# A change to a kernel

A Trainium2 kernel in raw Bass. Each change is traced through the code before it is run; then its result is given, and at the end why.

## The inputs

From the reference program:

~~~python
kernel_name = 'mk_xattn_ffn_d1_seqx_r4_0ca18f'
~~~

The reference program's inputs, by name, type and shape:

~~~text
x: float32 [16, 128, 1024]
ctx_4096: float32 [16, 128, 1024]
L0_xattn_Wq: float32 [512, 128]
L0_xattn_Wk: float32 [512, 128]
L0_xattn_Wv: float32 [512, 128]
L0_xattn_Wo: float32 [128, 512]
L0_xattn_bo: float32 [128]
L0_xattn_g: float32 [1, 128, 1]
L0_ffn_Wq: float32 [64, 1024]
L0_ffn_Wr: float32 [48, 64]
L0_ffn_aux_keys: float32 [256, 64]
L0_ffn_aux_values: float32 [256, 1024]
L0_ffn_Wvd: float32 [64, 1024]
L0_ffn_Wvu: float32 [1024, 64]
L0_ffn_Wu1: float32 [256, 1024]
L0_ffn_bu1: float32 [256]
L0_ffn_Wu2: float32 [1, 256]
L0_ffn_bu2: float32 [1]
L0_ffn_gate_w1: float32 []
L0_ffn_gate_bias: float32 []
L0_ffn_log_rel: float32 [256]
~~~

## The kernel

This version passes the check below. Parts that the changes do not touch are left out, as marked.

~~~python
import concourse.bass as bass
from concourse import mybir
from contextlib import ExitStack
F32 = mybir.dt.float32
F32R = mybir.dt.float32r
ALU = mybir.AluOpType
ACT = mybir.ActivationFunctionType
AX = mybir.AxisListType.X
P = 128
B = 16
C = 128
N = 1024
H, DH = 8, 64
HD = H * DH
T = HD // P
J = N // P
HALF = N // 2
PAIR = 2 * H
EARLY = 8
YB = 4
BY_VECTOR = 4
# ... lines 22 to 29 stand in the diff
BOT, RDIM, NSLOT, TOPK, VB = 64, 48, 256, 8, 64
UH = N // 4
UQ = UH + BOT
NEG = -3.0e38
TAU_LOW, TAU_HIGH, EARLY_EXIT = 0.5, 2.0, 0.05
def wait(engine, sem, value):
    if value > 0:
# ... lines 37 to 44 stand in the diff
    ctx = ExitStack()
    with ctx:
        def sb(name, shape, dt=F32, scope=ctx):
            return scope.enter_context(nc.sbuf_tensor(name, shape, dt))
        def sem(name):
            return ctx.enter_context(nc.semaphore(name))
        X = sb("x_all", [P, B, N])
        ident = sb("ident", [P, P])
        ones = sb("ones", [P, P])
        half_neg = sb("half_neg", [P, B])
        mv2 = sb("mv2", [P, B, 2])
        rstd2 = sb("rstd2", [P, B, 1])
        nb2 = sb("nb2", [P, B, 1])
        one_rstd2 = sb("one_rstd2", [P, B, 1])
        VV = sb("VV", [P, NSLOT // P, P])
# ... lines 60 to 66 stand in the diff
        xn = sb("xn", [P, N])
        bo_bc = sb("bo_bc", [P, C])
        g_in = sb("g_in", [P, 1])
        gs = sb("gs", [P, 1])
        qm = sb("qm", [P, PAIR])
        qsum = sb("qsum", [P, PAIR])
        qrec = sb("qrec", [P, 2, PAIR])
        nkm = sb("nkm", [P, T])
        ksum = sb("ksum", [P, 2, T])
        krec = sb("krec", [P, T])
        l2 = sb("l2", [P, J])
        rn = sb("rn", [P, J])
        st1 = sb("st1", [P, 12])
        st2 = sb("st2", [P, 12])
        mv1 = sb("mv1", [P, B, 2])
        osum = sb("osum", [P, 2])
        nm2 = sb("nm2", [P, 2])
        ssq = sb("ssq", [P, 1])
        ve = sb("ve", [P, 1])
        ve2 = sb("ve2", [P, 1])
        l2c = sb("l2c", [P, J])
        rstd = sb("rstd", [P, 1])
        nb = sb("nb", [P, 1])
        mr = sb("mr", [P, 1])
        mr2 = sb("mr2", [P, 1])
        att = ExitStack()
        ctx_in = sb("ctx_in", [P, N], scope=att)
        ctx_hi = sb("ctx_hi", [P, 2, N], F32R, att)
        ctx_lo = sb("ctx_lo", [P, 2, N], F32R, att)
        WkT = [sb(f"WkT{s}", [P, HD], F32R, att) for s in ("_hi", "_lo")]
        ek = sb("ek", [P, 2, N], scope=att)
        kt = sb("kt", [P, T, N], scope=att)
        xn_hi = sb("xn_hi", [P, 2, N], F32R, att)
        xn_lo = sb("xn_lo", [P, 2, N], F32R, att)
        WqT = [sb(f"WqT{s}", [P, HD], F32R, att) for s in ("_hi", "_lo")]
        ekT = sb("ekT", [P, T, QUAD, J * BLK], scope=att)
        ctxT = sb("ctxT", [P, 2, J, C], scope=att)
# ... lines 104 to 110 stand in the diff
        WoT_in = stage[:, 3 * HD:4 * HD].rearrange("p (t c) -> p t c", t=T)
        stage2 = X[:, B - 4:, :].rearrange("p b n -> p (b n)")
        valuesT = stage2[:, 0:2 * N].rearrange("p (j s) -> p j s", j=J)
        WvdT = stage2[:, 2 * N:2 * N + HD].rearrange("p (j d) -> p j d", j=J)
        keysT = stage2[0:BOT, 2 * N + HD:2 * N + HD + NSLOT]
        WrT = stage2[0:BOT, 3 * N:3 * N + RDIM]
        Wr_in = stage2[0:RDIM, 3 * N + 64:3 * N + 64 + BOT]
        rkT = stage2[0:RDIM, 3 * N + 256:3 * N + 256 + NSLOT]
        ffn = ExitStack()
        Wuq_in = sb("Wuq_in", [P, J, UQ], scope=ffn)
        WuqT = [sb(f"WuqT{s}", [P, J, UQ], F32R, ffn) for s in ("_hi", "_lo")]
        q_rows = sb("q_rows", [P, B, P], scope=ffn)
        hbuf = sb("hbuf", [P, 2, N], scope=ffn)
        bu1 = sb("bu1", [P, UH], scope=ffn)
        hT = [sb(f"hT{s}", [P, 2, J, C], F32R, ffn) for s in ("_hi", "_lo")]
        Wu2 = sb("Wu2", [P, UH], scope=ffn)
        units = sb("units", [P, 2, UH], scope=ffn)
        query = sb("query", [P, B, C], scope=ffn)
        WvuT_in = sb("WvuT_in", [P, N], scope=ffn)
        WvuT_hi = sb("WvuT_hi", [P, N], F32R, ffn)
        WvuT_lo = sb("WvuT_lo", [P, N], F32R, ffn)
        bu2 = sb("bu2", [P, 1], scope=ffn)
        gate_w = sb("gate_w", [P, 1], scope=ffn)
        gate_b = sb("gate_b", [P, 1], scope=ffn)
# ... lines 135 to 157 left out
        y_out = q_hd
        def ps(name, shape):
            return ctx.enter_context(nc.psum_tensor(name, shape, F32))
        q_slot = ps("q_slot", [P, N])
        k_slot = ps("k_slot", [P, N])
        turn = ps("turn", [P, N])
# ... lines 164 to 168 left out
        def unit_psum(b):
            return gm if b < EARLY else turn[:, b % 2 * HALF:(b % 2 + 1) * HALF]
# ... lines 171 to 173 left out
        w_psum = turn[:, 0:NSLOT]
        z_psum = turn[:, HALF:HALF + C]
# ... lines 176 to 183 left out
        def last_parts(b):
            return [slice(0, HALF), slice(HALF, N)] if b == B - 1 else [slice(0, N)]
# ... lines 186 to 220 left out
        x_norm = sem("x_norm")
        x_hi = sem("x_hi")
        x_split = sem("x_split")
        ctx_hi_done = sem("ctx_hi_done")
        ctx_lo_done = sem("ctx_lo_done")
        k_prod = sem("k_prod")
        k_max = sem("k_max")
        k_exp = sem("k_exp")
        k_T = sem("k_T")
        k_moved = [sem(f"k_moved{k}") for k in range(2)]
        k_moved_first = [sem(f"k_moved_first{k}") for k in range(2)]
        krec_done = sem("krec_done")
        g_prod = sem("g_prod")
        g_copied = sem("g_copied")
        m_prod = sem("m_prod")
        mt_copied = sem("mt_copied")
        mt_biased = sem("mt_biased")
        q_prod = sem("q_prod")
        q_max = sem("q_max")
        q_sub = sem("q_sub")
        q_exp = sem("q_exp")
        q_sum = sem("q_sum")
        q_rec = sem("q_rec")
# ... lines 244 to 252 stand in the diff
        ssq_done = sem("ssq_done")
        o_prod = sem("o_prod")
        o_copied = sem("o_copied")
        bo_halved = sem("bo_halved")
        l2_sum = sem("l2_sum")
        l2_clamped = sem("l2_clamped")
        rn_pow = sem("rn_pow")
        o_scaled = sem("o_scaled")
        o_T = sem("o_T")
        x1_done = sem("x1_done")
        stats2 = sem("stats2")
        mv2_done = sem("mv2_done")
        ve2_done = sem("ve2_done")
        rstd2_done = sem("rstd2_done")
        mr2_done = sem("mr2_done")
        one_rstd2_done = sem("one_rstd2_done")
        nb2_done = sem("nb2_done")
        wuq_hi = sem("wuq_hi")
        wuq_lo = sem("wuq_lo")
        query_ones = sem("query_ones")
        half3_done = sem("half3_done")
        varh_step = sem("varh_step")
        logv_done = sem("logv_done")
# ... lines 276 to 314 left out
        block = ctx.enter_context(nc.Block())
        PERIODS = B + 3
        TABLES, FFN_DMAS = 3, 5
        def has(b):
            return 0 <= b < B
        def moved(b):
            return MOVED * b - MOVED // 2 if b else 0
        @block.sync
        def _(sp):
            def load_ctx(b):
                wait(sp, ctx_hi_done, b)
                wait(sp, ctx_lo_done, b)
                sp.dma_start(ctx_in[:, :], ctx_rows[b]).then_inc(ctx_loaded, 16)
            def load_ctxT(b):
                wait(sp, g_prod, 2 * (b - 1))
                sp.dma_start(ctxT[:, b % 2, :, :], ctx_cols[b]).then_inc(ctxT_in[b % 2], 16)
            def load_x(b):
                sp.dma_start(X[:, b, :], x[b]).then_inc(x_in[b % 2], 16)
            def move_k(b, half):
                sp.wait_ge(k_T, 4 * b + 2 * half + 2)
                wait(sp, g_prod, 2 * (b - 1) + half + 1)
                for q in range(QUAD):
                    for a in range(QUAD // 2 if b == 0 else QUAD):
# ... lines 338 to 355 stand in the diff
                sp.dma_start(bu1[:, :], bu1_row.broadcast_to([P, UH])).then_inc(ffn_in, 16)
                sp.wait_ge(q_prod, 4 * B)
                sp.wait_ge(g_prod, 2 * B)
                sp.wait_ge(m_prod, B)
                for src, dst in ((Wu2_row.broadcast_to([P, UH]), Wu2[:, :]),
                                 (bu2_row.broadcast_to([P, 1]), bu2[:, :]),
                                 (gate_w_row.broadcast_to([P, 1]), gate_w[:, :]),
                                 (gate_b_row.broadcast_to([P, 1]), gate_b[:, :])):
                    sp.dma_start(dst, src).then_inc(ffn_in, 16)
                sp.dma_start(WvuT_in[:, :], WvuT_raw).then_inc(wvu_in, 16)
            sp.dma_start(WkT_in, WkT_raw).then_inc(k_weights_in, 16)
            load_ctx(0)
            load_x(0)
            sp.dma_start(WqT_in, WqT_raw).then_inc(q_weights_in, 16)
            sp.dma_start(Wv_in, Wv_rows).then_inc(head_weights_in, 16)
            sp.dma_start(WoT_in, WoT_rows).then_inc(head_weights_in, 16)
            load_ctxT(0)
            load_ctx(1)
            load_x(1)
            sp.dma_start(ident[:, :], identity).then_inc(ident_in, 16)
            sp.dma_start(bo_bc[:, :], bo_row.broadcast_to([P, C])).then_inc(side_in, 16)
            sp.dma_start(g_in[:, :], g_col).then_inc(side_in, 16)
            load_ctxT(1)
            for b in range(B + 1):
                if 2 <= b + 1 < B:
# ... lines 381 to 406 stand in the diff
            parts = 0
            for b in range(B - BY_VECTOR, B):
                for cols in last_parts(b):
                    parts += 1
                    sp.wait_ge(y_last, parts)
                    sp.dma_start(out[b][:, cols], y_out[:, b % YB, cols]).then_inc(out_stored[b % YB], 16)
            for k in range(YB):
                sp.wait_ge(out_stored[k], 16 * (B // YB + (k == YB - 1)))
        @block.tensor
        def _(pe):
            def product(dst, lhs, rhs):
                nc.tensor.matmul(dst, lhs[0], rhs[0], start=True, stop=False)
                nc.tensor.matmul(dst, lhs[1], rhs[0], start=False, stop=False)
                return nc.tensor.matmul(dst, lhs[0], rhs[1], start=False, stop=True)
            def k_tile(b, i):
                pe.wait_ge(ctx_lo_done, b + 1)
                wait(pe, k_exp, 4 * b + i - (4 * b + i <= 4))
                for n in range(2):
                    cols = slice(n * HALF, (n + 1) * HALF)
                    last = product(k_psum(b, i)[:, cols], [w[:, i * P:(i + 1) * P] for w in WkT],
                                   [ctx_hi[:, b % 2, cols], ctx_lo[:, b % 2, cols]])
                last.then_inc(k_prod, 1)
            def q_pair(b, i):
                pe.wait_ge(x_split, b + 1)
                wait(pe, q_sub, 4 * b + i)
                for n in range(2):
                    rows = slice((2 * i + n) * P, (2 * i + n + 1) * P)
                    last = product(q_slot[:, n * HALF:(n + 1) * HALF],
                                   [xn_hi[:, b % 2, rows], xn_lo[:, b % 2, rows]], [w[:, :] for w in WqT])
                last.then_inc(q_prod, 1)
            def q_turn(b, i):
                pe.wait_ge(q_mul, 4 * b + i + 1)
                for t in range(T):
                    for n in range(2):
                        last = nc.tensor.transpose(turn[:, (2 * t + n) * P:(2 * t + n + 1) * P],
                                                   qs_sb[:, i % 2, n * HALF + t * P:n * HALF + (t + 1) * P],
                                                   ident[:, :])
                last.then_inc(q_T, 1)
            def g_part(b, half, js):
                if js[0] == 0:
                    pe.wait_ge(k_moved[half], moved(b + 1))
                    if b == 0:
                        pe.wait_ge(k_moved_first[half], MOVED // 2)
                    if half == 0:
                        pe.wait_ge(ctxT_in[b % 2], 16 * (b // 2 + 1))
                        wait(pe, mt_copied, b)
                cols = slice(half * 2 * P, (half + 1) * 2 * P)
                for j in js:
                    last = nc.tensor.matmul(gm[:, cols], ctxT[:, b % 2, j, :], ekT[:, 2 * half:2 * half + 2, :, j * BLK:(j + 1) * BLK],
                                            start=(j == 0), stop=(j == J - 1))
                if js[-1] == J - 1:
                    last.then_inc(g_prod, 1)
            def m_product(b):
                pe.wait_ge(g_copied, b + 1)
                for h in range(H):
                    r = DH * (h % 2)
                    last = nc.tensor.matmul(gm[r:r + DH, (h // 2) * C:(h // 2 + 1) * C],
# ... lines 464 to 473 stand in the diff
                        pe.wait_ge(score_ready, 2)
# ... lines 475 to 497 stand in the diff
                for h in range(H):
                    r = DH * (h % 2)
                    last = nc.tensor.matmul(turn[:, place(h) * C:(place(h) + 1) * C], Wv_in[r:r + DH, h // 2, :],
                                            WoT_in[r:r + DH, h // 2, :], start=True, stop=True)
                last.then_inc(u_prod, 1)
            def value_products(s):
                pe.wait_ge(values_in, 16 * 2)
                for j in range(J):
                    last = nc.tensor.matmul(ob[:, s * VB:(s + 1) * VB], valuesT[:, j, s * P:(s + 1) * P],
                                            WvdT[:, j, :], start=(j == 0), stop=(j == J - 1))
                last.then_inc(vv_prod, 1)
            def router_product():
                pe.wait_ge(table_in, 16 * TABLES)
                nc.tensor.matmul(ob[0:RDIM, NSLOT:2 * NSLOT], WrT, keysT, start=True, stop=True).then_inc(rk_prod, 1)
            def score_product():
                pe.wait_ge(vv_copied, 1)
                pe.wait_ge(rk_copied, 1)
                nc.tensor.matmul(ob[0:BOT, 0:NSLOT], Wr_in, rkT, start=True, stop=True).then_inc(b1_prod, 1)
            def h_transpose(b, k):
                pe.wait_ge(h_done, b + 1)
                wait(pe, hT_hi_done, b - 1)
                wait(pe, hT_lo_done, b - 1)
                for j in range(J):
                    last = nc.tensor.transpose(slot[k][:, j * P:(j + 1) * P], hbuf[:, k, j * P:(j + 1) * P],
                                               ident[:, :])
                last.then_inc(h_T, 1)
            def hidden_products(b, k):
# ... lines 525 to 530 left out
                for j in range(J):
                    for n, (a, c) in enumerate(((0, 0), (1, 0), (0, 1))):
                        last = nc.tensor.matmul(dst[:, 0:UQ], hT[a][:, k, j, :], WuqT[c][:, j, :],
                                                start=(j == 0 and n == 0), stop=(j == J - 1 and n == 2))
                last.then_inc(units_prod, 1)
            def query_transpose(b, k):
                pe.wait_ge(rows_copied, max(b, EARLY - 1) + 1)
                wait(pe, query_done, b - 1)
                nc.tensor.transpose(query_psum(b), q_rows[:, b, :], ident[:, :]).then_inc(rows_T, 1)
# ... lines 540 to 559 left out
                        pe.wait_ge(x1_done, B)
                    if b < B - 1:
                        hidden_products(b, b % 2)
                if b > EARLY:
                    if b == EARLY + 1:
                        pe.wait_ge(units_biased, EARLY)
                        pe.wait_ge(o_copied, 2 * B)
                        pe.wait_ge(query_ones, 1)
                    if b == EARLY + 5:
                        pe.wait_ge(normv_step, 1)
                    for n in queries(b):
                        query_transpose(n, n % 2)
                if b == B - 2:
                    pe.wait_ge(log_rel_in, 16 * 2)
                    for n in range(2):
                        score(n)
                if b == B - 1:
                    hidden_products(b, b % 2)
                    pe.wait_ge(query_done, B - 2)
                    for n in range(2, 4):
                        score(n)
            used = []
            def take_turn(user, b, i=0):
                if used:
# ... lines 584 to 590 stand in the diff
                    used.append((x1_done, b + 1))
            pe.wait_ge(k_weights, 2)
            for b in range(PERIODS):
                p, o, e = b - 1, b - 2, b - 3
                for i in range(4):
                    if has(b):
                        k_tile(b, i)
                    if b == 1 and i == 0:
                        value_products(0)
                    if b == 1 and i == 1:
# ... lines 601 to 608 stand in the diff
                        q_turn(qb, qi)
                    if has(p):
                        if p == 0 and i == 0:
                            pe.wait_ge(q_weights, 2)
                            pe.wait_ge(k_exp, 4)
                        q_pair(p, i)
                        if p > 0 and i == 0:
                            g_part(p, 0, range(0, 4))
                        if i == 1:
                            g_part(p, 0, range(4 if p > 0 else 0, 8))
                        if i == 2:
                            g_part(p, 1, range(0, 8))
                        if i == 3:
                            m_product(p)
                    if has(e) and i == 2:
                        take_turn(o_turn, e)
                        o_turn(e)
                    if has(o):
                        o_pair(o, i)
                    if b == 0 and i == 3:
                        head_products()
                    if b == 1 and i == 2:
                        score_product()
                    if b == B and i == 3:
# ... lines 633 to 638 left out
            def w_transpose(b, k):
                pe.wait_ge(w_done, b + 1)
                wait(pe, wT_copied, b)
                for s in range(NSLOT // P):
                    last = nc.tensor.transpose(w_psum[:, s * C:(s + 1) * C], w_sb[:, k, s * P:(s + 1) * P],
                                               ident[:, :])
                last.then_inc(w_T, 1)
            def z_product(b, k):
                pe.wait_ge(wT_copied, b + 1)
                wait(pe, z_split, b)
                for s in range(NSLOT // P):
                    last = nc.tensor.matmul(z_psum, VV[:, s, :], wT[:, k, s, :], start=(s == 0),
                                            stop=(s == NSLOT // P - 1))
                last.then_inc(z_prod, 1)
            def f_product(b, k):
# ... lines 654 to 660 left out
                for n in range(2):
                    cols = slice(n * HALF, (n + 1) * HALF)
                    nc.tensor.matmul(slot[k][:, cols], zT[:, k, :], WvuT_hi[:, cols], start=True, stop=False)
                    last = nc.tensor.matmul(slot[k][:, cols], zT[:, k, :], WvuT_lo[:, cols], start=False, stop=True)
                last.then_inc(f_prod, 1)
# ... lines 666 to 680 left out
        def _(act):
            def ctx_high(b):
                act.wait_ge(ctx_loaded, 16 * (b + 1))
                wait(act, k_prod, 4 * (b - 1))
                nc.scalar.copy(ctx_hi[:, b % 2, :], ctx_in[:, :]).then_inc(ctx_hi_done, 1)
            def x_layernorm(b):
                act.wait_ge(x_rstd, b + 1)
                act.wait_ge(x_nb, b + 1)
                wait(act, x_split, b)
                nc.scalar.activation(xn[:, :], X[:, b, :], ACT.Identity, bias=nb[:, :],
                                     scale=rstd[:, :]).then_inc(x_norm, 1)
            def x_high(b):
                act.wait_ge(x_norm, b + 1)
                wait(act, q_prod, 4 * (b - 1))
                nc.scalar.copy(xn_hi[:, b % 2, :], xn[:, :]).then_inc(x_hi, 1)
            def k_exponential(b, i):
                act.wait_ge(k_max, 4 * b + i + 1)
                wait(act, k_T, 4 * b + i - 1)
                wait(act, krec_done, b - 1)
                nc.scalar.activation(ek[:, i % 2, :], k_psum(b, i)[:, :], ACT.Exp, bias=nkm[:, i:i + 1],
                                     accum_out=ksum[:, b % 2, i:i + 1]).then_inc(k_exp, 1)
            def g_copy(b):
                act.wait_ge(g_prod, 2 * (b + 1))
                wait(act, m_prod, b)
                nc.scalar.copy(g_sb[:, :], gm[:, :]).then_inc(g_copied, 1)
            def q_exponential(b, i):
# ... lines 707 to 713 stand in the diff
                act.wait_ge(o_prod, 4 * b + 2 * (half + 1))
                wait(act, x1_done, b - 1)
                if half == 0:
                    wait(act, ssq_done, min(b - 1, RESIDUAL_BY_VECTOR))
                wait(act, l2_sum, 2 * b)
                nc.scalar.copy(o_sb[:, b % 2, 4 * half:4 * half + 4, :],
                               ob[:, :].rearrange("p (j c) -> p j c", c=C)).then_inc(o_copied, 1)
            def o_square(b, half):
                act.wait_ge(o_copied, 2 * b + half + 1)
                wait(act, rn_pow, b)
                wait(act, l2_sum, 2 * b + half)
                for j in range(4 * half, 4 * half + 4):
                    last = nc.scalar.activation(junk[:, j % 4, :], o_sb[:, b % 2, j, :], ACT.Square,
                                                accum_out=l2[:, j:j + 1])
                last.then_inc(l2_sum, 1)
            def o_scale(b):
                act.wait_ge(o_T, b + 1)
                act.wait_ge(gs_done, 1)
                wait(act, nm2_done, b - 1)
                nc.scalar.activation(o_sb[:, b % 2, :, :].rearrange("p j c -> p (j c)"), turn[:, :], ACT.Copy,
                                     scale=gs[:, :], accum_out=osum[:, b % 2:b % 2 + 1]).then_inc(o_back, 1)
            def square_sum(b):
                act.wait_ge(x1_done, b + 1)
                act.wait_ge(nm2_done, b + 1)
                wait(act, ve2_done, b)
                nc.scalar.activation(o_sb[:, b % 2, :, :].rearrange("p j c -> p (j c)"), X[:, b, :], ACT.Square,
                                     bias=nm2[:, b % 2:b % 2 + 1], accum_out=ssq[:, :]).then_inc(ssq_done, 1)
            def mt_scale(b):
                act.wait_ge(m_prod, b + 1)
                act.wait_ge(krec_done, b + 1)
                wait(act, o_prod, 4 * (b - 1))
                for t in range(T):
                    last = nc.scalar.mul(mt_sb[:, b % 2, t, :], gm[:, t * C:(t + 1) * C], krec[:, t:t + 1])
                last.then_inc(mt_copied, 1)
# ... lines 748 to 783 left out
            ctx_high(1)
            k_exponential(0, 1)
            x_high(0)
            k_exponential(0, 2)
            k_exponential(0, 3)
            for b in range(PERIODS):
                p, o, e = b - 1, b - 2, b - 3
                for i in range(4):
                    if i == 0 and has(o):
                        mt_scale(o)
                    if i == 0 and has(e):
                        o_copy(e, 1)
                    if i == 2 and has(o):
                        o_copy(o, 0)
                    if b == B + 1 and i == 0:
                        act.wait_ge(q_prod, 4 * B)
                        act.wait_ge(m_prod, B)
                        hT_high(0, 0)
                        h_scale(1, 1)
                    qb, qi = (p, i - 1) if i else (o, 3)
                    if has(qb):
                        q_exponential(qb, qi)
                    if 0 < b < B:
                        k_exponential(b, i)
# ... lines 808 to 815 stand in the diff
                    if i == 0 and has(e):
                        o_square(e, 1)
                    if i == 3 and has(o):
                        o_square(o, 0)
                    if i == 3 and 0 <= e < RESIDUAL_BY_VECTOR:
                        o_scale(e)
                    if i == 1 and 0 < b < B:
                        x_layernorm(b)
                    if i == 1 and 0 <= e - 1 < RESIDUAL_BY_VECTOR:
                        square_sum(e - 1)
                    if i == 2:
                        if has(p):
                            g_copy(p)
                        if 0 < b < B:
                            x_high(b)
                    if b == 1 and i == 0:
                        act.wait_ge(u_prod, 1)
                        nc.scalar.mul(U[:, :, :].rearrange("p h c -> p (h c)"), turn[:, :],
                                      float(DH) ** -0.5).then_inc(u_done, 1)
                    if b == 1 and i == 1:
                        act.wait_ge(vv_prod, NSLOT // P)
                        act.wait_ge(rk_prod, 1)
                        nc.scalar.copy(VV[:, :, :].rearrange("p s (r d) -> p s r d", d=VB),
                                       ob[:, 0:2 * VB].rearrange("p (s d) -> p s d", d=VB).unsqueeze(2).broadcast_to(
                                           [P, NSLOT // P, P // VB, VB])).then_inc(vv_copied, 1)
                        nc.scalar.copy(rkT, ob[0:RDIM, NSLOT:2 * NSLOT]).then_inc(rk_copied, 1)
                        act.wait_ge(score_zeros, 1)
                        nc.scalar.mul(scoreB[0:BOT, NSLOT:2 * NSLOT], keysT,
                                      float(BOT) ** -0.5).then_inc(score_ready, 1)
                    if b == 1 and i == 3:
                        act.wait_ge(b1_prod, 1)
                        nc.scalar.mul(scoreB[0:BOT, 0:NSLOT], ob[0:BOT, 0:NSLOT],
# ... lines 848 to 902 left out
        def _(pool):
# ... lines 904 to 922 left out
            def q_scale(b, i):
                pool.wait_ge(q_rec, 4 * b + i + 1)
                e = qs_sb[:, i % 2, :].rearrange("p (m d) -> p m d", d=DH)
                nc.gpsimd.tensor_tensor(e, e, qrec[:, i % 2, :].unsqueeze(2).broadcast_to([P, PAIR, DH]),
                                        ALU.mult).then_inc(q_mul, 1)
# ... lines 928 to 932 left out
            def norm_scale(b):
# ... lines 934 to 938 left out
                nc.gpsimd.tensor_tensor(o_sb[:, b % 2, :, :], o_sb[:, b % 2, :, :],
                                        rn[:, :].unsqueeze(2).broadcast_to([P, J, C]), ALU.mult).then_inc(o_scaled, 1)
            def residual(b):
                pool.wait_ge(o_back, b + 1)
                nc.gpsimd.tensor_tensor(X[:, b, :], X[:, b, :], o_sb[:, b % 2, :, :].rearrange("p j c -> p (j c)"),
                                        ALU.add).then_inc(x1_done, 1)
                nc.gpsimd.tensor_scalar(mv2[:, b, 0:1], osum[:, b % 2:b % 2 + 1], 1.0 / N, mv1[:, b, 0:1], ALU.mult,
# ... lines 946 to 950 left out
            def rstd2_pow(b):
                if b < RESIDUAL_BY_VECTOR:
                    pool.wait_ge(ssq_done, b + 1)
                    nc.gpsimd.tensor_scalar(mv2[:, b, 1:2], ssq[:, :], 1.0 / N, None, ALU.mult).then_inc(mv2_done, 1)
# ... lines 955 to 974 left out
            def move_k(half):
                pool.wait_ge(k_T, 2 * half + 2)
                for q in range(QUAD):
                    for a in range(QUAD // 2, QUAD):
                        nc.gpsimd.dma_start(ekT[q * BLK:(q + 1) * BLK, 2 * half:2 * half + 2, a, :],
                                            kt[a * BLK:(a + 1) * BLK, 2 * half:2 * half + 2,
                                               q * J * BLK:(q + 1) * J * BLK]).then_inc(k_moved_first[half], 16)
# ... lines 982 to 993 left out
            for b in range(PERIODS):
                p, o, e = b - 1, b - 2, b - 3
                for i in range(4):
                    if i == 0 and has(o):
                        mt_bias(o)
                    if i == 0 and 0 <= e - 1 < RESIDUAL_BY_VECTOR:
# ... lines 1000 to 1004 left out
                    qb, qi = (p, i - 1) if i else (o, 3)
                    if has(qb):
                        q_scale(qb, qi)
                    if i == 0 and 0 < b < B:
                        rstd_pow(b)
                    if i == 0 and has(e - 1) and e - 1 >= RESIDUAL_BY_VECTOR:
                        rstd2_pow(e - 1)
                    if i == 3 and 0 <= e - 1 < RESIDUAL_BY_VECTOR:
# ... lines 1013 to 1045 left out
        def _(dve):
            V = nc.vector
# ... lines 1048 to 1052 left out
                wait(dve, x_nb, b)
                wait(dve, x_rstd, b)
                V.bn_aggr(mv1[:, b, :], st1[:, :]).then_inc(x_mv, 1)
            def x_bias():
                dve.wait_ge(x_rstd, 1)
                V.scalar_tensor_tensor(nb[:, :], mv1[:, 0, 0:1], -1.0, rstd[:, :], ALU.mult,
                                       ALU.mult).then_inc(x_nb, 1)
            def k_maximum(b, i):
                dve.wait_ge(k_prod, 4 * b + i + 1)
                V.tensor_reduce(nkm[:, i:i + 1], k_psum(b, i)[:, :], AX, ALU.max, negate=True).then_inc(k_max, 1)
            def k_turn(b, i):
                dve.wait_ge(k_exp, 4 * b + i + 1)
                wait(dve, k_moved[i // 2], moved(b))
                if b == 1:
                    dve.wait_ge(k_moved_first[i // 2], MOVED // 2)
                V.transpose(kt[:, i, :], ek[:, i % 2, :]).then_inc(k_T, 1)
            def k_scale(b):
                dve.wait_ge(k_exp, 4 * (b + 1))
                wait(dve, mt_copied, b)
                V.reciprocal(krec[:, :], ksum[:, b % 2, :]).then_inc(krec_done, 1)
            def q_shift(b, i):
                n = 4 * b + i
                q = q_slot[:, :].rearrange("p (m d) -> p m d", d=DH)
                dve.wait_ge(q_prod, n + 1)
# ... lines 1077 to 1086 stand in the diff
                n = 4 * b + i
                dve.wait_ge(q_exp, n + 1)
                wait(dve, q_rec, n)
                V.tensor_reduce(qsum[:, :], qs_sb[:, i % 2, :].rearrange("p (m d) -> p m d", d=DH), AX,
                                ALU.add).then_inc(q_sum, 1)
# ... lines 1092 to 1103 stand in the diff
                V.scalar_tensor_tensor(X[:, b, :], turn[:, :], gs[:, :], X[:, b, :], ALU.mult,
                                       ALU.add).then_inc(x1_done, 1)
            def statistics(b):
                dve.wait_ge(x1_done, b + 1)
                wait(dve, mv2_done, b)
                for s in range(2):
                    V.bn_stats(st2[:, 6 * s:6 * s + 6], X[:, b, s * HALF:(s + 1) * HALF]).then_inc(stats2, 1)
                dve.wait_ge(stats2, 2 * (b - RESIDUAL_BY_VECTOR + 1))
                V.bn_aggr(mv2[:, b, :], st2[:, :]).then_inc(mv2_done, 1)
            def hT_low(b, k):
                dve.wait_ge(hT_hi_done, b + 1)
                wait(dve, units_prod, b - 1)
                V.tensor_tensor(hT[1][:, k, :, :], slot[k][:, :].rearrange("p (j c) -> p j c", j=J),
                                hT[0][:, k, :, :].bitcast(F32), ALU.subtract).then_inc(hT_lo_done, 1)
            def unit_bias(b, k):
                dve.wait_ge(units_prod, b + 1)
                wait(dve, learned_done, b - 1)
                V.tensor_tensor(units[:, k, :], unit_psum(b)[:, 0:UH], bu1[:, :], ALU.add).then_inc(units_biased, 1)
            def query_rows(b):
                V.tensor_copy(q_rows[:, b, 0:BOT], unit_psum(b)[:, UH:UQ]).then_inc(rows_copied, 1)
            def query_copy(b, k):
                dve.wait_ge(rows_T, b + 1)
                V.tensor_copy(query[:, b, :], query_psum(b)).then_inc(query_done, 1)
            def unit_weights(b, k):
# ... lines 1128 to 1183 left out
            def finish(b, k):
# ... lines 1185 to 1188 left out
                for cols in last_parts(b):
                    V.scalar_tensor_tensor(y_out[:, b % YB, cols], slot[k][:, cols], oscale[:, b, :], X[:, b, cols],
# ... lines 1191 to 1229 left out
                            ALU.subtract).then_inc(ctx_lo_done, 1)
            x_statistics(0)
            weights_low(WqT, WqT_in, q_weights)
            x_bias()
            k_maximum(0, 0)
            for i in range(1, 4):
                k_maximum(0, i)
                k_turn(0, i - 1)
            for b in range(PERIODS):
                p, o, e = b - 1, b - 2, b - 3
                for i in range(4):
                    kb, ki = (b, i - 1) if i else (p, 3)
                    if has(kb) and b > 0:
                        k_turn(kb, ki)
                    if b == B + 1 and i == 0:
                        hT_low(0, 0)
                    if 0 < b < B:
                        k_maximum(b, i)
                    qb, qi = (p, i - 1) if i else (o, 3)
                    if has(qb):
                        q_reciprocal(qb, qi)
                    if i == 0 and 0 < b < B:
                        x_statistics(b)
# ... lines 1253 to 1261 stand in the diff
                        residual(e)
                    if i == 3 and has(e) and e >= RESIDUAL_BY_VECTOR:
                        statistics(e)
                    if b == 0 and i == 3:
                        dve.wait_ge(side_in, 16 * 2)
                        V.tensor_scalar_mul(bo_bc[:, :], bo_bc[:, :], 0.5).then_inc(bo_halved, 1)
                        V.tensor_scalar_mul(gs[:, :], g_in[:, :], float(C) ** 0.5).then_inc(gs_done, 1)
                    if b == B and i == 2:
                        dve.wait_ge(k_T, 4 * B)
                        dve.wait_ge(wuq_hi, 1)
                        V.tensor_tensor(WuqT[1][:, :, :], Wuq_in[:, :, :], WuqT[0][:, :, :].bitcast(F32),
                                        ALU.subtract).then_inc(wuq_lo, 1)
                    if early_step(b, i) >= 0:
                        hidden_step(early_step(b, i))
            for n, src in enumerate((bu2, gate_w, gate_b)):
                last = V.tensor_scalar_mul(half3[:, n:n + 1], src[:, :], 0.5)
            last.then_inc(half3_done, 1)
            dve.wait_ge(rstd2_done, B)
            V.tensor_tensor(varh[:, :], mv2[:, :, 1], rstd2[:, :, 0], ALU.mult).then_inc(varh_step, 1)
            dve.wait_ge(varh_step, 1)
            V.tensor_tensor(varh[:, :], varh[:, :], rstd2[:, :, 0], ALU.mult).then_inc(varh_step, 1)
            for b in range(EARLY, B + 1):
                if b == EARLY + 1:
# ... lines 1285 to 1321 left out
def layouts(a):
# ... lines 1323 to 1328 left out
    return {
        "x": a["x"],
        "ctx_rows": ctx,
        "ctx_cols": ctx.reshape(B, C, QUAD, J, BLK).transpose(0, 2, 4, 3, 1).reshape(B, P, J, C),
        "WqT_raw": a["L0_xattn_Wq"].T,
        "WkT_raw": a["L0_xattn_Wk"].T,
        "Wv_rows": tiles(a["L0_xattn_Wv"]),
        "WoT_rows": tiles(a["L0_xattn_Wo"].T),
        "bo_row": row("L0_xattn_bo"),
        "g_col": a["L0_xattn_g"].reshape(C, 1),
        "Wuq_cols": tiles(np.concatenate([a["L0_ffn_Wu1"].T, a["L0_ffn_Wq"].T], axis=1)),
        "Wvd_cols": tiles(a["L0_ffn_Wvd"].T),
        "values_cols": tiles(a["L0_ffn_aux_values"].T),
        "WvuT_raw": np.concatenate([a["L0_ffn_Wvu"].T] * 2, axis=0),
        "keysT_raw": a["L0_ffn_aux_keys"].T,
        "WrT_raw": a["L0_ffn_Wr"].T,
# ... lines 1345 to 1353 left out
def kernel(**inputs):
# ... lines 1355 to 1359 left out
    aps = {n: nc.dram_tensor(n, a.shape, mybir.dt.from_np(a.dtype), kind="ExternalInput").ap()
           for n, a in arrays.items()}
    out = nc.dram_tensor("out", (B, C, N), F32, kind="ExternalOutput").ap()
# ... lines 1363 to 1365 left out
~~~

## The check

Each version is built for the chip and then run in the instruction-level simulator with its race detector on. The run must end, and the outputs must be finite and agree with the reference within bounds. A version can fail by a data race, a semaphore race, a deadlock, NaN or inf, wrong values, a read of memory that it has not written, or a refusal by the build. The simulator fills memory that was never written with NaN and refuses most reads of bytes that still belong to an earlier tile.

## Change 1, to the kernel above

~~~diff
--- before.py
+++ after.py
@@ -22,8 +22,6 @@
 BLK = 32
 QUAD = P // BLK
 MOVED = 16 * QUAD * QUAD
-BY_BLOCKS = (1, 3)
-BY_PE = tuple(i for i in range(4) if i not in BY_BLOCKS)
 RESIDUAL_BY_VECTOR = B - 3
 LN_EPS = 1e-5
 NORM_FLOOR = 1e-24
@@ -37,8 +35,6 @@
         engine.wait_ge(sem, value)
 def place(h):
     return (h % 2) * (H // 2) + h // 2
-def turned_by_pe(b, i):
-    return len(BY_PE) * b + sum(t <= i for t in BY_PE)
 def attention_ffn_kernel(nc, x, ctx_rows, ctx_cols, WqT_raw, WkT_raw, Wv_rows, WoT_rows, bo_row, g_col, Wuq_cols,
                          Wvd_cols, values_cols, WvuT_raw, keysT_raw, WrT_raw, Wr_raw, bu1_row, Wu2_row, bu2_row,
                          gate_w_row, gate_b_row, log_rel_row, identity, out):
@@ -60,7 +56,6 @@
         scoreB = sb("scoreB", [P, 2 * NSLOT])
         q_hd = sb("q_hd", [P, 4, N])
         qs_sb = sb("qs_sb", [P, 2, N])
-        qt = sb("qt", [P, len(BY_BLOCKS), N])
         junk = sb("junk", [P, 4, C])
         mt_sb = sb("mt_sb", [P, 2, T, C])
         o_sb = sb("o_sb", [P, 2, J, C])
@@ -104,7 +99,6 @@
         g_sb = sb("g_sb", [P, HD], scope=att)
         U = sb("U", [P, H, C], scope=att)
         att.close()
-        q_turned = nc.dram_tensor("q_turned", (2, len(BY_BLOCKS), P, QUAD, 2 * T * BLK), F32, kind="Internal").ap()
         stage = q_hd[:, :, :].rearrange("p t n -> p (t n)")
         WqT_in, WkT_in = stage[:, 0:HD], stage[:, HD:2 * HD]
         Wv_in = stage[:, 2 * HD:3 * HD].rearrange("p (t c) -> p t c", t=T)
@@ -244,9 +238,6 @@
         q_mul = sem("q_mul")
         q_T = sem("q_T")
         q_copied = sem("q_copied")
-        q_blocks = sem("q_blocks")
-        q_written = [sem(f"q_written{i}") for i in BY_BLOCKS]
-        q_back = [sem(f"q_back{i}") for i in BY_BLOCKS]
         o_back = sem("o_back")
         mean2_done = sem("mean2_done")
         nm2_done = sem("nm2_done")
@@ -338,18 +329,6 @@
                         sp.dma_start(ekT[q * BLK:(q + 1) * BLK, 2 * half:2 * half + 2, a, :],
                                      kt[a * BLK:(a + 1) * BLK, 2 * half:2 * half + 2,
                                         q * J * BLK:(q + 1) * J * BLK]).then_inc(k_moved[half], 16)
-            def q_out(b, i):
-                n = BY_BLOCKS.index(i)
-                sp.wait_ge(q_blocks, len(BY_BLOCKS) * b + n + 1)
-                wait(sp, q_back[n], 16 * QUAD * (b - 1))
-                sp.dma_start(q_turned[b % 2, n].rearrange("p q x -> p (q x)"), qt[:, n, :]).then_inc(q_written[n], 16)
-            def q_in(b, i):
-                n = BY_BLOCKS.index(i)
-                sp.wait_ge(q_written[n], 16 * (b + 1))
-                wait(sp, o_prod, 4 * (b - 1) + i + 1)
-                for q in range(QUAD):
-                    sp.dma_start(q_hd[q * BLK:(q + 1) * BLK, i, :].rearrange("r (a x) -> r a x", a=QUAD),
-                                 q_turned[b % 2, n, :, q, :].rearrange("(a r) x -> r a x", a=QUAD)).then_inc(q_back[n], 16)
             def ffn_tables():
                 for half in range(2):
                     sp.wait_ge(k_moved[half], moved(B))
@@ -381,26 +360,14 @@
                     load_x(b + 1)
                 if has(b):
                     move_k(b, 0)
-                for i in (0, 1):
-                    if i in BY_BLOCKS and has(b - 1):
-                        q_out(b - 1, i)
                 if 2 <= b < B:
                     load_ctxT(b)
                 if 2 <= b + 2 < B:
                     load_ctx(b + 2)
-                for i in (0, 1):
-                    if i in BY_BLOCKS and has(b - 1):
-                        q_in(b - 1, i)
                 if has(b):
                     move_k(b, 1)
                 else:
                     ffn_tables()
-                for i in (2, 3):
-                    if i in BY_BLOCKS and has(b - 1):
-                        q_out(b - 1, i)
-                for i in (2, 3):
-                    if i in BY_BLOCKS and has(b - 1):
-                        q_in(b - 1, i)
             for b in range(B - BY_VECTOR):
                 sp.wait_ge(y_ready, b + 1)
                 sp.dma_start(out[b], y_out[:, b % YB, :]).then_inc(out_stored[b % YB], 16)
@@ -464,10 +431,7 @@
                                             g_sb[:, h * DH:(h + 1) * DH], U[:, place(h), :], start=True, stop=True)
                 last.then_inc(m_prod, 1)
             def o_pair(b, i):
-                if i in BY_BLOCKS:
-                    pe.wait_ge(q_back[BY_BLOCKS.index(i)], 16 * QUAD * (b + 1))
-                else:
-                    pe.wait_ge(q_copied, turned_by_pe(b, i))
+                pe.wait_ge(q_copied, 4 * b + i + 1)
                 if i == 0:
                     pe.wait_ge(mt_biased, b + 1)
                     if b == 0:
@@ -475,23 +439,17 @@
                 if i % 2 == 0:
                     wait(pe, o_copied, 2 * b + i // 2)
                 by_pe = q_hd[:, i, :].rearrange("p (t n x) -> p t n x", t=T, n=2)
-                by_blocks = q_hd[:, i, :].rearrange("p (n x t) -> p t n x", t=T, n=2)
                 for n in range(2):
                     j = 2 * i + n
                     for t in range(T):
-                        q = (by_blocks if i in BY_BLOCKS else by_pe)[:, t, n, :]
+                        q = by_pe[:, t, n, :]
                         last = nc.tensor.matmul(ob[:, (j % 4) * C:(j % 4 + 1) * C], q, mt_sb[:, b % 2, t, :],
                                                 start=(t == 0), stop=(t == T - 1))
                 last.then_inc(o_prod, 1)
             def o_turn(b):
                 pe.wait_ge(o_scaled, b + 1)
                 for j in range(J):
-                    tile = turn[:, (j // 2) * 2 * P:(j // 2 + 1) * 2 * P]
-                    if j // 2 in BY_BLOCKS:
-                        cols = tile.rearrange("p (n h a x) -> p h a n x", n=2, h=2, a=2)[:, j % 2, :, :, :]
-                    else:
-                        cols = tile[:, (j % 2) * P:(j % 2 + 1) * P]
-                    last = nc.tensor.transpose(cols, o_sb[:, b % 2, j, :], ident[:, :])
+                    last = nc.tensor.transpose(turn[:, j * P:(j + 1) * P], o_sb[:, b % 2, j, :], ident[:, :])
                 last.then_inc(o_T, 1)
             def head_products():
                 pe.wait_ge(head_weights_in, 16 * 2)
@@ -584,7 +542,7 @@
                     copied, n = used.pop()
                     pe.wait_ge(copied, n)
                 if user is q_turn:
-                    used.append((q_copied, turned_by_pe(b, i)))
+                    used.append((q_copied, 4 * b + i + 1))
                 elif b < RESIDUAL_BY_VECTOR:
                     used.append((o_back, b + 1))
                 else:
@@ -601,8 +559,8 @@
                         value_products(1)
                         router_product()
                     qb, qi = (p, i - 2) if i >= 2 else (o, i + 2)
-                    if has(qb) and qi in BY_PE:
-                        if qb == 0 and qi == BY_PE[0]:
+                    if has(qb):
+                        if qb == 0 and qi == 0:
                             pe.wait_ge(u_done, 1)
                             pe.wait_ge(ident_in, 16)
                         take_turn(q_turn, qb, qi)
@@ -707,7 +665,7 @@
                 act.wait_ge(q_sub, 4 * b + i + 1)
                 nc.scalar.activation(qs_sb[:, i % 2, :], qs_sb[:, i % 2, :], ACT.Exp).then_inc(q_exp, 1)
             def q_copy(b, i):
-                act.wait_ge(q_T, turned_by_pe(b, i))
+                act.wait_ge(q_T, 4 * b + i + 1)
                 wait(act, o_prod, 4 * (b - 1) + i + 1)
                 nc.scalar.copy(q_hd[:, i, :], turn[:, :]).then_inc(q_copied, 1)
             def o_copy(b, half):
@@ -808,8 +766,8 @@
                     if i == 1 and 0 < b and has(b + 1):
                         ctx_high(b + 1)
                     qb, qi = (p, i - 2) if i >= 2 else (o, i + 2)
-                    if has(qb) and qi in BY_PE:
-                        if qb == 0 and qi == BY_PE[0]:
+                    if has(qb):
+                        if qb == 0 and qi == 0:
                             act.wait_ge(k_weights, 2)
                             act.wait_ge(q_weights, 2)
                         q_copy(qb, qi)
@@ -1077,10 +1035,7 @@
                 wait(dve, q_sub, n)
                 V.tensor_reduce(qm[:, :], q, AX, ALU.max).then_inc(q_max, 1)
                 dve.wait_ge(q_max, n + 1)
-                if n >= 2 and (n - 2) % 4 in BY_PE:
-                    dve.wait_ge(q_T, turned_by_pe((n - 2) // 4, (n - 2) % 4))
-                if n >= 2 and (n - 2) % 4 in BY_BLOCKS:
-                    dve.wait_ge(q_blocks, len(BY_BLOCKS) * ((n - 2) // 4) + BY_BLOCKS.index((n - 2) % 4) + 1)
+                wait(dve, q_T, n - 1)
                 V.tensor_tensor(qs_sb[:, i % 2, :].rearrange("p (m d) -> p m d", d=DH), q,
                                 qm[:, :].unsqueeze(2).broadcast_to([P, PAIR, DH]), ALU.subtract).then_inc(q_sub, 1)
             def q_reciprocal(b, i):
@@ -1092,12 +1047,6 @@
                 dve.wait_ge(q_sum, n + 1)
                 wait(dve, q_mul, n - 1)
                 V.reciprocal(qrec[:, i % 2, :], qsum[:, :]).then_inc(q_rec, 1)
-            def q_block_turn(b, i):
-                n = BY_BLOCKS.index(i)
-                dve.wait_ge(q_mul, 4 * b + i + 1)
-                wait(dve, q_written[n], 16 * b)
-                V.transpose(qt[:, n, :].rearrange("p (m x t) -> p m t x", m=QUAD * 2, t=T),
-                            qs_sb[:, i % 2, :].rearrange("p (m q x) -> p q m x", q=QUAD, m=2 * T)).then_inc(q_blocks, 1)
             def residual(b):
                 dve.wait_ge(o_T, b + 1)
                 dve.wait_ge(x1_done, b)
@@ -1253,9 +1202,6 @@
                     if i == 1:
                         if has(p):
                             k_scale(p)
-                    qb, qi = (p, i - 2) if i >= 2 else (o, i + 2)
-                    if has(qb) and qi in BY_BLOCKS:
-                        q_block_turn(qb, qi)
                     if has(p):
                         q_shift(p, i)
                     if i == 2 and has(e) and e >= RESIDUAL_BY_VECTOR:
~~~

### Trace

**Step 1: the hunks in order.**
- Constants `BY_BLOCKS`, `BY_PE` and function `turned_by_pe` go.
- SBUF `qt` (2·1024 fp32, 8 KiB per partition) and the DRAM tensor `q_turned` go.
- Semaphores `q_blocks`, `q_written`, `q_back` go.
- SP: `q_out` and `q_in` and their four call loops go.
- PE `o_pair`: all i wait on `q_copied >= 4b+i+1`, and the operand is always the `by_pe` view of `q_hd`.
- PE `o_turn`: plain destination `turn[:, j*P:(j+1)*P]`.
- PE `take_turn`: the release value of a `q_turn` becomes `4*b+i+1`.
- PE loop: `q_turn` runs for every qi, so also at steps i = 3 (p,1) and i = 1 (o,3).
- ACT: `q_copy` waits `q_T >= 4b+i+1` and runs for every qi, at the same two added steps.
- DVE: `q_shift` waits `q_T >= n-1`; `q_block_turn` and its call go.

**Step 2: names and space.** Every printed use of the removed names is removed: `turned_by_pe` in `o_pair`, `take_turn`, `q_copy`, `q_shift`; `q_back` in `o_pair` and on SP; `q_written` and `q_blocks` on SP and DVE. The left-out lines cannot be inspected for others. SBUF only shrinks.

**Step 3: layout of the turned q.** For i = 1 and 3 `q_turn` writes `turn[:, (2*t+n)*P : ...]`, `q_copy` copies straight into `q_hd[:, i, :]`, and `o_pair` reads `"p (t n x) -> p t n x"` with n=2, t=T=4. Column (2t+n)·128+x agrees on both sides. The output row order is then x in natural order, so `o_turn` to `turn[:, j*P:(j+1)*P]` is the right one for every j. For j//2 in (0, 2) the old code gave `(j//2)*2P + (j%2)*P`, which is j·P. The values are consistent.

**Step 4: the reuse of `qs_sb` and `q_hd`.** Does `q_shift` still protect `qs_sb[:, i%2]`? Shift n overwrites the slot of n-2, whose reader is now always `q_turn` number n-2, which makes `q_T` equal n-1. `wait(dve, q_T, n - 1)` is exactly that. For n = 0 and 1 nothing is waited, and no earlier reader exists.

Does `q_copy` for i = 1 or 3 overwrite a live `q_hd` slice? `wait(act, o_prod, 4*(b-1)+i+1)` covers the previous `o_pair`. For b = 0 the slices alias the staged weights. `WqT_in` and `WkT_in` are the two halves of `q_hd[:, 0, :]`; ACT waits `k_weights >= 2` and `q_weights >= 2` before `q_copy(0, 0)`. `Wv_in` and `WoT_in` lie in `q_hd[:, 1, :]`; their reader `head_products` comes earlier on PE, with PE waiting `u_done` before its first `q_turn`. TensorE matmuls complete in program order, as the Trainium skill's TensorE page states, so the `q_T` that ACT waits for implies those reads have ended. Both overlays hold.

**Step 5: PE order against DVE, ordinary step.** At step i, PE issues `q_turn(qb, qi)` and then `q_pair(p, i)`. `q_shift(p, i)` needs `q_prod` of that pair and `q_T` of index n-2, which is the `q_turn` of the same step. `q_turn` needs `q_mul`, from Pool's `q_scale` called one step earlier. For (p,1) at i = 3, `q_scale(p,1)` is called at i = 2. No cycle among these.

**Step 6: the users of `turn`.** The new question is how the added `q_turn` steps interleave with `o_turn`. On PE within a period b:
- i=0: `q_turn(o,2)`
- i=1: `q_turn(o,3)`
- i=2: `q_turn(p,0)`, later in the step `take_turn(o_turn, e)` and `o_turn(e)`
- i=3: `q_turn(p,1)`, new.

`take_turn` pops the last user's release: `copied, n = used.pop()` and `pe.wait_ge(copied, n)`. After an `o_turn` with b < RESIDUAL_BY_VECTOR (13) it stores `used.append((o_back, b + 1))`.

Trips:
- b=1: no `has(o)`. i=2 `q_turn(0,0)`, and i=3 `q_turn(0,1)` waits `q_copied >= 1`, from ACT's i=2. Fine.
- b=2: i=0 `q_turn(0,2)` waits `q_copied >= 2`; i=1 `q_turn(0,3)` waits 3; i=2 `q_turn(1,0)` waits 4; i=3 `q_turn(1,1)` waits 5. Here e = -1, so no `o_turn`. Each count comes from ACT's `q_copy` one step earlier. Fine.
- b=3: p=2, o=1, e=0. i=2: `q_turn(2,0)` gives `q_T` = 9; then `take_turn(o_turn, 0)` waits `q_copied >= 9`, and `o_turn(0)` runs, leaving `(o_back, 1)`. i=3: `take_turn(q_turn, 2, 1)` does `pe.wait_ge(o_back, 1)` before `q_turn(2,1)`.

**Step 7: who raises `o_back` to 1?** Only `o_scale(0)` on ACT among the printed lines: `...accum_out=osum[...]).then_inc(o_back, 1)`. Its call is `if i == 3 and 0 <= e < RESIDUAL_BY_VECTOR: o_scale(e)`, at b=3, i=3.

ACT's order inside that step: `q_exponential(2,1+1)`, `k_exponential(3,3)`, then the `q_copy(qb, qi)` block, then `o_square(1,0)`, then `o_scale(0)`. With i=3, (qb,qi) = (p,1) = (2,1), so `q_copy(2,1)` stands ahead of `o_scale(0)`.

`q_copy(2,1)` begins with `act.wait_ge(q_T, 4*2+1+1)`, that is `q_T >= 10`. So far `q_T` is 9: four each from batches 0 and 1, and `q_turn(2,0)`. The tenth increment belongs to `q_turn(2,1)`, which PE holds behind `o_back >= 1`.

So ACT waits for PE's `q_turn(2,1)`, and PE waits for ACT's `o_scale(0)`, which is behind the waiting instruction on ACT's own stream. Waits stop an engine's stream in order, so neither side can go on.

**Step 8: can something open the cycle?** `o_back` might be raised elsewhere, but Pool's `residual` only waits for it, and DVE's `residual` runs for e >= 13 and reads `turn` directly. `used` is empty only before the first user, so the pop does happen. Before the change, the next `q_turn` after `o_turn(0)` was (o,2) at the next period's i=0, after ACT's i=3 had finished with `o_scale`; step 3 had neither a `q_turn` nor a `q_copy`, since 1 was not in `BY_PE`. The cycle is new.

**Step 9: the rest, briefly.** `q_turn(o,3)` at i=1 follows `q_turn(o,2)` with `q_copy(o,2)` at ACT's i=0: no cycle. For e >= 13 the release is `x1_done` from DVE's `residual(e)` at i=2, after `q_shift(p,2)` on that stream; no circle with ACT is visible. The removed SP transfers leave no printed waiter.

**Step 10: weighing.** Layouts, overlays and counts hold, and no race was found in what leads up to period 3. The cycle is fixed by program order on two engines and does not depend on timing. The forecast is that the run stops in period 3, step 3, with PE on `o_back >= 1` and ACT on `q_T >= 10`, and the other engines stall behind them.

Verdict before the run: it deadlocks (chance of passing: 3 in 100).

### Result

The version deadlocked.

~~~text
DeadlockException: Deadlock detected!
simulate(): machine quiescent with 5 timeline(s) still parked — deadlock:
  Core 0: ACT waits for PE, PE waits for ACT.
  Core 0: ACT is stuck at I-4849 (EventSemaphore, just before kernel.py:670): q_T (Sem165) is 9 and must be >= 10. PE I-1266 (Matmult, kernel.py:408) would add 1, but comes 8 instructions after I-1258, where PE is stuck; 54 more instructions would add to it.
  Core 0: PE is stuck at I-1258 (EventSemaphore, just before kernel.py:408): o_back (Sem167) is 0 and must be >= 1. ACT I-4860 (Activation, kernel.py:691) would add 1, but comes 8 instructions after I-4849, where ACT is stuck; 12 more instructions would add to it.
  Core 0: PL is stuck at I-6474 (EventSemaphore, just before kernel.py:889): mt_copied (Sem156) is 2 and must be >= 3. ACT I-4867 (Activation, kernel.py:704) would add 1, but comes 13 instructions after I-4849, where ACT is stuck; 13 more instructions would add to it.
  Core 0: SP is stuck at I-195 (EventSemaphore, just before kernel.py:329): k_T (Sem147) is 15 and must be >= 16. DVE I-7498 (StreamTranspose, kernel.py:1026) would add 1, but comes 5 instructions after I-7491, where DVE is stuck; 48 more instructions would add to it.
  Core 0: DVE is stuck at I-7491 (EventSemaphore, just before kernel.py:1036): q_prod (Sem158) is 11 and must be >= 12. PE I-1274 (Matmult, kernel.py:387) would add 1, but comes 15 instructions after I-1258, where PE is stuck; 52 more instructions would add to it.
~~~

## Trying a fix

Step 7 found this cycle: PE at I-1258 needs `o_back` 1, whose increment I-4860 follows ACT's I-4849, which needs `q_T` 10 from PE's I-1266. A repair must put `o_scale(e)` before `q_copy(p, 1)` on ACT, matching PE's order `o_turn(e)`, `q_turn(p, 1)`.

~~~diff
--- before.py
+++ after.py
@@ -766,4 +766,6 @@
                     if i == 1 and 0 < b and has(b + 1):
                         ctx_high(b + 1)
+                    if i == 3 and 0 <= e < RESIDUAL_BY_VECTOR:
+                        o_scale(e)
                     qb, qi = (p, i - 2) if i >= 2 else (o, i + 2)
                     if has(qb):
@@ -776,6 +778,4 @@
                     if i == 3 and has(o):
                         o_square(o, 0)
-                    if i == 3 and 0 <= e < RESIDUAL_BY_VECTOR:
-                        o_scale(e)
                     if i == 1 and 0 < b < B:
                         x_layernorm(b)
~~~

At i = 3 `o_scale(e)` needs `o_T` from PE's i = 2, so it can raise `o_back` before `q_copy(p, 1)` waits. It now also precedes `o_square(o, 0)`, but the two use opposite `o_sb` halves and the square keeps its own waits. The remaining risk is a later cycle through left-out Pool or FFN lines, or an ordering that the removed SP transfers supplied; the printed waits show neither, so passing is likely. Chance of passing: 85 in 100.

The patched version passed the check.

The run confirms that no deadlock is left and that outputs and races pass; the patched version was not run on a chip. The patch cures the fault and keeps the whole change. It gives up the place of `o_square(o, 0)` ahead of `o_scale(e)` on ACT. "A repair must put `o_scale(e)` before `q_copy(p, 1)` on ACT" is too strong: by the printed waits, PE could instead issue `o_turn(e)` after `q_turn(p, 1)` at i = 3. That order was not run, and left-out lines could bear on it.

## Why change 1 failed

The deciding rule comes from the code and the message: an engine does not pass an unmet wait in its own stream, so two streams that hand `turn` to each other must agree on its users' order.

Before the change `qi in BY_PE` excluded index 1, so step 3 held neither `q_turn` nor `q_copy`, and `o_scale` could stand after the place of `q_copy`.

A chip would hang too (not run): the Trainium skill's hang page lists unsatisfiable semaphore waits as a cause.

The trace in hindsight. Steps 6 and 7 decided it, and both hold.

Step 8 dismissed other sources of `o_back` from printed lines, while part of Pool's `residual` is left out. The message supports it: one named increment and 12 more make 13, which equals `RESIDUAL_BY_VECTOR`.

The doubts closed in steps 3, 4 and 9 (the plain layout of all four tiles, the staged weights under `q_hd`, the `x1_done` release for e >= 13) are settled for the check by the patched version, which differs only in the place of `o_scale` and passed.

To carry over. When a change adds a user to a PSUM buffer that is handed on by turns, place the new wait and its copy-out in each engine's order, and check that the call releasing the previous user does not stand behind the new copy-out on the same engine.
